# A change to a kernel

A Trainium2 kernel in Tile for eight cores. Each change is traced through the code before it is run; then its result is given, and at the end why.

## The inputs

From the reference program:

~~~python
kernel_name = 'mk_seq_postln_d1_jaxref_r8_6734e9'
~~~

The reference program's inputs, by name, type and shape, before any split over the cores:

~~~text
L0_attn_x: bfloat16 [8, 256, 128]
L0_attn_Wq: bfloat16 [128, 128]
L0_attn_bq: bfloat16 [128]
L0_attn_Wk: bfloat16 [128, 8]
L0_attn_bk: bfloat16 [8]
L0_attn_Wv: bfloat16 [128, 8]
L0_attn_bv: bfloat16 [8]
L0_attn_Wo: bfloat16 [128, 128]
L0_attn_bo: bfloat16 [128]
L0_ffn_g1: bfloat16 [128]
L0_ffn_g2: bfloat16 [128]
L0_ffn_wq: bfloat16 [128, 1024]
L0_ffn_wk: bfloat16 [128, 256]
L0_ffn_wv: bfloat16 [128, 256]
L0_ffn_wo: bfloat16 [1024, 128]
L0_ffn_router_w: bfloat16 [128, 8]
L0_ffn_router_b: bfloat16 [8]
L0_ffn_w1: bfloat16 [8, 128, 256]
L0_ffn_w2: bfloat16 [8, 128, 256]
L0_ffn_w3: bfloat16 [8, 256, 128]
~~~

## The kernel

This version passes the check below. Parts that the changes do not touch are left out, as marked.

~~~python
import numpy as np
import concourse.bass as bass
import concourse.tile as tile
from concourse import mybir
F32 = mybir.dt.float32
F32R = mybir.dt.float32r
BF = mybir.dt.bfloat16
U32 = mybir.dt.uint32
ALU = mybir.AluOpType
ACTF = mybir.ActivationFunctionType
AX = mybir.AxisListType
def input_shard_spec():
    return {"L0_attn_x": (("core_a", "core_b", "hbm"), None, None)}
def _tables():
    t = np.arange(256, dtype=np.float32)
    fr = (1.0 / 10000.0 ** (np.arange(0, 8, 2, dtype=np.float32) / np.float32(8))).astype(np.float32)
    ang = (t[:, None] * fr[None, :]).astype(np.float32)
    s1, c1 = np.sin(ang), np.cos(ang)
    C1 = np.concatenate([c1, -c1], 1).reshape(2, 128, 8).transpose(1, 0, 2).reshape(128, 16)
    S1 = np.concatenate([s1, s1], 1).reshape(2, 128, 8).transpose(1, 0, 2).reshape(128, 16)
    th = (10000.0 ** (-np.arange(0, 64, 2, dtype=np.float32) / 64)).astype(np.float32)
    tk = np.outer(t, th).astype(np.float32)
# ... lines 23 to 25 left out
    iota = np.tile(np.arange(8, dtype=np.float32)[None], (128, 1))
# ... lines 27 to 29 left out
def kernel(tc, ins, outs):
    nc = tc.nc
    out = outs[0]
    A = {k[8:]: v for k, v in ins.items() if k.startswith("L0_attn_")}
# ... lines 34 to 39 left out
    PE, ACT, DVE, POOL = mybir.EngineType.PE, mybir.EngineType.Activation, mybir.EngineType.DVE, mybir.EngineType.Pool
    NV = 128
    with ExitStack() as es:
        cp = es.enter_context(tc.sbuf_pool(name="const", bufs=1))
        wk_ = es.enter_context(tc.sbuf_pool(name="work", bufs=1))
        ppool = es.enter_context(tc.sbuf_pool(name="pp", bufs=4))
        psS = es.enter_context(tc.psum_pool(name="psS", bufs=2))
        psm = es.enter_context(tc.psum_pool(name="psm", bufs=1))
        tiles = {}
        def T(shape, dt, name):
            if name not in tiles:
                tiles[name] = wk_.tile(shape, dt, name=name)
            return tiles[name]
        def bank(i, shape, dt=F32, name="sm"):
            return psm.tile(shape, dt, tag="b%d" % i, name="%s_b%d" % (name, i))
        es.enter_context(tc.manual_schedule(engines={PE, ACT, DVE, POOL}))
        warmt = cp.tile([128, 512], BF, name="warmt")
        nc.vector.memset(warmt[:], 0.0)
        wps = bank(3, [128, 512], name="warm")
        def warm(n, cols=512):
            for _ in range(n):
                nc.tensor.matmul(wps[:, 0:cols], lhsT=warmt[:, 0:128], rhs=warmt[:, 0:cols], start=True, stop=True)
        x_sb = cp.tile([128, 2, 128], BF, name="x_sb")
        nc.sync.dma_start(out=x_sb[:], in_=A["x"].rearrange("o (q p) c -> p (o q) c", p=128))
        wall = cp.tile([128, 144], BF, name="wall")
        ball = cp.tile([1, 144], BF, name="ball")
# ... lines 66 to 71 left out
        sc_sb = cp.tile([128, 40], F32, name="sc_sb")
# ... lines 73 to 76 left out
        wo1 = cp.tile([128, 128], BF, name="wo1")
        nc.sync.dma_start(out=wo1[:], in_=A["Wo"][:, :])
        bob = cp.tile([128, 128], BF, name="bob")
        nc.sync.dma_start(out=bob[:], in_=A["bo"][:].partition_broadcast(128))
        g1 = cp.tile([128, 1], BF, name="g1")
        nc.sync.dma_start(out=g1[:], in_=Fi["g1"][:].unsqueeze(1))
        wk2 = cp.tile([128, 256], BF, name="wk2")
        nc.sync.dma_start(out=wk2[:], in_=Fi["wk"][:, :])
        wq2 = cp.tile([128, 1024], BF, name="wq2")
        nc.sync.dma_start(out=wq2[:], in_=Fi["wq"][:, :])
        tab2 = cp.tile([128, 2, 256], F32, name="tab2")
        nc.sync.dma_start(out=tab2[:], in_=ropec_d[:, :].rearrange("p (a t) -> p a t", a=2))
        wv2 = cp.tile([128, 256], BF, name="wv2")
        nc.sync.dma_start(out=wv2[:], in_=Fi["wv"][:, :])
        wo2 = cp.tile([128, 8, 128], BF, name="wo2")
        nc.sync.dma_start(out=wo2[:], in_=Fi["wo"].rearrange("(k p) d -> p k d", p=128))
        g2 = cp.tile([128, 1], BF, name="g2")
        nc.sync.dma_start(out=g2[:], in_=Fi["g2"][:].unsqueeze(1))
        g2b16 = cp.tile([128, 128], BF, name="g2b16")
        g2b = cp.tile([128, 128], F32, name="g2b")
        nc.sync.dma_start(out=g2b16[:], in_=Fi["g2"][:].partition_broadcast(128))
        rw_b = cp.tile([128, 8], BF, name="rw_b")
        nc.sync.dma_start(out=rw_b[:], in_=Fi["router_w"][:, :])
        rbb = cp.tile([128, 8], BF, name="rbb")
        nc.sync.dma_start(out=rbb[:], in_=Fi["router_b"][:].partition_broadcast(128))
        pid = nc.sync.partition_id()
        rmask = cp.tile([1, 8], F32, name="rmask_sb")
        nc.sync.dma_start(out=rmask[:], in_=rmask_d[bass.ds(pid, 1), :])
        rmb = cp.tile([1, 8, 128], BF, name="rmb")
        w1 = cp.tile([128, 8, 256], BF, name="w1")
        nc.sync.dma_start(out=w1[:], in_=Fi["w1"].rearrange("e d h -> d e h"))
        w2 = cp.tile([128, 8, 256], BF, name="w2")
        nc.sync.dma_start(out=w2[:], in_=Fi["w2"].rearrange("e d h -> d e h"))
        w3 = cp.tile([128, 8, 2, 128], BF, name="w3")
        nc.sync.dma_start(out=w3[:], in_=Fi["w3"].rearrange("e (c p) d -> p e c d", p=128))
        idf = cp.tile([128, 128], F32, name="idf")
        idb = cp.tile([128, 128], BF, name="idb")
        onesb = cp.tile([128, 128], BF, name="onesb")
# ... lines 115 to 118 left out
        utri = cp.tile([128, 128], BF, name="utri")
        ustr = cp.tile([128, 128], BF, name="ustr")
        nc.gpsimd.affine_select(out=utri[:], in_=onesb[:], pattern=[[1, 128]], compare_op=ALU.is_ge, fill=0.0, base=0, channel_multiplier=-1)
        nc.gpsimd.affine_select(out=ustr[:], in_=onesb[:], pattern=[[1, 128]], compare_op=ALU.is_gt, fill=0.0, base=0, channel_multiplier=-1)
        vst = wk_.tile([128, 2, NV], F32R, name="vst")
        vf = wk_.tile([128, 2, 8], F32, name="vf")
# ... lines 125 to 127 left out
        xT = wk_.tile([128, 2, 128], BF, name="xT")
# ... lines 129 to 132 left out
        R = wk_.tile([128, 2, 17, 8], F32, name="R")
        Rb = wk_.tile([128, 2, 17, 8], F32, name="Rb")
# ... lines 135 to 145 left out
        Q32 = wk_.tile([128, 2, 16, 4, 8], BF, name="Q32")
        K32 = wk_.tile([128, 2, 4, 4, 8], BF, name="K32")
# ... lines 148 to 154 left out
        QT = wk_.tile([128, 4, 2, 128], BF, name="QT")
        KT = wk_.tile([128, 2, 128], BF, name="KT")
# ... lines 157 to 173 left out
        wq2s = cp.tile([128, 1024], BF, name="wq2s")
        wk2s = cp.tile([128, 256], BF, name="wk2s")
        g1f = cp.tile([128, 1], F32, name="g1f")
        g2f = cp.tile([128, 1], F32, name="g2f")
        xb = wk_.tile([128, 2, 128], F32, name="xb")
        onesf = cp.tile([1, 128], F32, name="onesf")
        mhalf = cp.tile([128, 2, 1], F32, name="mhalf")
        v2h = wk_.tile([128, 2, 4, 66], F32R, name="v2h")
        nc.vector.memset(v2h[:, :, :, 64:66].bitcast(F32), 1.0)
        nc.vector.memset(mhalf[:], -0.5)
        nc.vector.memset(onesf[:], 1.0)
        def swap_copy(eng, dst, src, h, d):
            dv = dst.rearrange("p (h a d) -> p h a d", a=2, d=d)
            sv = src.rearrange("p (h a d) -> p h a d", a=2, d=d)
            eng.tensor_copy(dv[:, :, 0, :], sv[:, :, 1, :])
            eng.tensor_copy(dv[:, :, 1, :], sv[:, :, 0, :])
        R128 = float(np.sqrt(128.0))
        h2 = wk_.tile([128, 2, 129], F32, name="h2")
        nc.vector.memset(h2[:, :, 128:129], float(np.sqrt(128.0 * 1e-6)))
        ebase = cp.tile([128, 2, 1], F32, name="ebase")
        nc.vector.memset(ebase[:], float(np.e))
        one2 = cp.tile([128, 2, 1], F32, name="one2")
        mone2 = cp.tile([128, 2, 1], F32, name="mone2")
        o1 = wk_.tile([128, 2, 16, 8], F32, name="o1")
        o1w = wk_.tile([128, 2, 16, 16], F32, name="o1w")
        po = [bank(2, [128, 512]), bank(0, [128, 512])]
        def score_chunk(ps, lhs, rhs):
            for kb, lo, hi in ((0, 0, 256), (1, 256, 384)):
                for i in range(2):
                    nc.tensor.matmul(ps[:, i, lo:hi], lhsT=lhs(i, kb), rhs=rhs(i, kb), start=True, stop=True)
        def exp_mask(ps, scale):
            P = ppool.tile([128, 2, 384], F32R, name="P", tag="P")
            nc.scalar.activation(P[:], ps[:, :, 0:384], ACTF.Exp, scale=scale)
            for b in (0, 256):
                pv = P[:, :, b : b + 128]
                nc.gpsimd.affine_select(out=pv, in_=pv.bitcast(F32), pattern=[[0, 2], [1, 128]], compare_op=ALU.is_ge, fill=0.0, base=0, channel_multiplier=-1)
            return P
        Ps = {}
        for s in range(8 + 3):
            if s >= 3:
                P = Ps.pop(s - 3)
                for i in range(2):
                    h = 2 * (s - 3) + i
                    o_ = slice(18 * h, 18 * h + NV)
                    nc.tensor.matmul(po[0][:, o_], lhsT=P[:, i, 0:128], rhs=vst[:, 0, :], start=True, stop=True)
                    nc.tensor.matmul(po[1][:, o_], lhsT=P[:, i, 128:256], rhs=vst[:, 0, :], start=True, stop=False)
                    nc.tensor.matmul(po[1][:, o_], lhsT=P[:, i, 256:384], rhs=vst[:, 1, :], start=False, stop=True)
            if s < 8:
                ps = psS.tile([128, 2, 512], F32, tag="S", name="S")
                def lhs(i, kb, s=s):
                    r = 32 * ((2 * s + i) % 4)
                    return KT[r : r + 32, kb, :]
                def rhs(i, kb, s=s):
                    h = 2 * s + i
                    r = 32 * (h % 4)
                    return QT[r : r + 32, h // 4, kb:2, :].rearrange("p q t -> p (q t)")
                score_chunk(ps, lhs, rhs)
                Ps[s] = exp_mask(ps, float(1.0 / np.sqrt(8.0)))
            if s == 1:
                warm(3)
            if s == 2:
                warm(2)
            if s == 2:
                nc.vector.tensor_copy(g1f[:], g1[:])
                nc.vector.tensor_scalar(out=g2f[:], in0=g2[:], scalar1=R128, scalar2=None, op0=ALU.mult)
                nc.vector.tensor_scalar(out=g2b[:], in0=g2b16[:], scalar1=R128, scalar2=None, op0=ALU.mult)
                nc.vector.tensor_tensor(out=xb[:], in0=x_sb[:], in1=bob[:].unsqueeze(1).to_broadcast([128, 2, 128]), op=ALU.add)
                nc.vector.tensor_copy(rmb[:], rmask[:].unsqueeze(2).to_broadcast([1, 8, 128]))
                nc.vector.memset(one2[:], 1.0)
                nc.vector.memset(mone2[:], -1.0)
                swap_copy(nc.vector, wk2s[:], wk2[:], 4, 32)
                swap_copy(nc.vector, wq2s[:], wq2[:], 16, 32)
        warm(4)
        rec1 = wk_.tile([128, 2, 16, 1], F32, name="rec1")
        pvs = [po[q][:, 0:288].rearrange("p (h d) -> p h d", d=18) for q in range(2)]
        for q in range(2):
            nc.vector.reciprocal(rec1[:, q], pvs[q][:, :, 16:17])
        for q in range(2):
            nc.vector.tensor_tensor(out=o1w[:, q], in0=pvs[q][:, :, 0:16], in1=rec1[:, q].to_broadcast([128, 16, 16]), op=ALU.mult)
        for q in range(2):
            nc.vector.tensor_tensor(out=o1[:, q], in0=o1w[:, q, :, 0:8], in1=o1w[:, q, :, 8:16], op=ALU.add)
        def rsqrt(dst, src):
            nc.gpsimd.tensor_tensor(out=dst, in0=src, in1=mhalf[:], op=ALU.pow)
        def mid1(fast):
            o1h = T([128, 2, 128], BF, name="o1h")
            o1l = T([128, 2, 128], BF, name="o1l")
            h1 = T([128, 2, 128], F32, name="h1")
            pots = [bank(1, [128, 128]), bank(2, [128, 128])]
            pas = bank(0, [128, 2, 128])
            for q in range(2):
                nc.tensor.transpose(pots[q][:], o1[:, q].rearrange("p h d -> p (h d)"), idf[:])
                nc.scalar.copy(o1h[:, q], pots[q][:])
                nc.vector.tensor_tensor(out=o1l[:, q], in0=pots[q][:], in1=o1h[:, q], op=ALU.subtract)
            for q in range(2):
                nc.tensor.matmul(pas[:, q, :], lhsT=o1h[:, q, :], rhs=wo1[:], start=True, stop=False)
                nc.tensor.matmul(pas[:, q, :], lhsT=o1l[:, q, :], rhs=wo1[:], start=False, stop=True)
            if fast:
                warm(6)
            st1 = T([128, 2, 6], F32, name="st1")
            mv1 = T([128, 2, 2], F32, name="mv1")
            nc.vector.tensor_tensor(out=h1[:], in0=pas[:], in1=xb[:], op=ALU.add)
            for q in range(2):
                nc.vector.bn_stats(st1[:, q, :], h1[:, q, :])
# ... lines 277 to 279 left out
            ms1 = T([128, 2, 1], F32, name="ms1")
            nc.vector.tensor_scalar(out=ms1[:], in0=mv1[:, :, 1:2], scalar1=1.0 + 1e-6, scalar2=1e-11, op0=ALU.mult, op1=ALU.add)
            nc.vector.tensor_scalar(out=rs1[:], in0=mv1[:, :, 1:2], scalar1=1e-5, scalar2=None, op0=ALU.add)
            rsqrt(ms1[:], ms1[:])
            rsqrt(rs1[:], rs1[:])
            x1 = T([128, 2, 128], F32, name="x1")
            x1p = T([128, 2, 128], F32, name="x1p")
            xn = T([128, 2, 128], F32, name="xn")
            xnh = T([128, 2, 128], BF, name="xnh")
            xnl = T([128, 2, 128], BF, name="xnl")
            for q in range(2):
                nc.vector.tensor_scalar(out=xn[:, q], in0=h1[:, q], scalar1=mv1[:, q, 0:1], scalar2=ms1[:, q, :], op0=ALU.subtract, op1=ALU.mult)
            pxs = [bank(1, [128, 128]), bank(2, [128, 128])]
            for q in range(2):
                nc.tensor.transpose(pxs[q][:], xn[:, q, :], idf[:])
                nc.scalar.mul(xnh[:, q], pxs[q][:], g1f[:])
                nc.vector.scalar_tensor_tensor(out=xnl[:, q], in0=pxs[q][:], scalar=g1f[:], in1=xnh[:, q], op0=ALU.mult, op1=ALU.subtract)
            if fast:
                warm(2)
            return h1, mv1, rs1, x1, x1p, xnh, xnl
        h1, mv1, rs1, x1, x1p, xnh, xnl = mid1(True)
        xh = xnh[:].rearrange("p q t -> p (q t)")
        xl = xnl[:].rearrange("p q t -> p (q t)")
        v2l = wk_.tile([128, 2, 4, 64], BF, name="v2l")
        v2f = wk_.tile([128, 2, 4, 64], F32, name="v2f")
        pab = [None]
        def proj(wp, wsw, pr=None):
            if pr is None:
                pr = bank(0, [128, 2, 256], name="proj")[:]
            for a, w in enumerate((wp, wsw)):
                nc.tensor.matmul(pr[:, a, :], lhsT=w, rhs=xh, start=True, stop=False)
                nc.tensor.matmul(pr[:, a, :], lhsT=w, rhs=xl, start=False, stop=True)
            return pr
        def rope2(pr, dst):
            ab = ppool.tile([128, 2, 256], F32, name="ab", tag="ab")
            nc.vector.tensor_tensor(out=ab[:], in0=pr, in1=tab2[:], op=ALU.mult)
            nc.vector.tensor_tensor(out=dst, in0=ab[:, 0, :], in1=ab[:, 1, :], op=ALU.add)
        def wcols(w, c):
            return w[:, 128 * c : 128 * c + 128]
        k2T = wk_.tile([128, 2, 256], F32, name="k2T")
        q2T = wk_.tile([128, 8, 256], F32, name="q2T")
        o2 = wk_.tile([128, 2, 16, 64], F32, name="o2")
        rec2 = wk_.tile([128, 2, 16, 1], F32, name="rec2")
        oTh = wk_.tile([128, 8, 256], BF, name="oTh")
        oTl = wk_.tile([128, 8, 256], BF, name="oTl")
        def x1_out():
            for q in range(2):
                nc.gpsimd.tensor_scalar(out=x1[:, q], in0=h1[:, q], scalar1=mv1[:, q, 0:1], scalar2=rs1[:, q, :], op0=ALU.subtract, op1=ALU.mult)
            for q in range(2):
                for b in range(2):
                    nc.sync.dma_start(out=x1p[64 * q : 64 * q + 64, b, :], in_=x1[b::2, q, :])
        fills = [psS.tile([128, 2, 2, 256], F32, tag="S", name="S") for _ in range(2)]
        pk0 = proj(wcols(wk2, 0), wcols(wk2s, 0), fills[0][:, 0])
        pq0 = proj(wcols(wq2, 0), wcols(wq2s, 0), fills[0][:, 1])
        rope2(pk0, k2T[:, 0, :])
        pv = bank(2, [128, 2, 256])
        for q in range(2):
            nc.tensor.matmul(pv[:, q, :], lhsT=xnh[:, q, :], rhs=wv2[:], start=True, stop=False)
            nc.tensor.matmul(pv[:, q, :], lhsT=xnl[:, q, :], rhs=wv2[:], start=False, stop=True)
        rope2(pq0, q2T[:, 0, :])
        pvv = pv[:].rearrange("p q (h d) -> p q h d", h=4)
        nc.scalar.copy(v2h[:, :, :, 0:64], pvv)
        rope2(proj(wcols(wk2, 1), wcols(wk2s, 1), fills[1][:, 0]), k2T[:, 1, :])
        nc.vector.tensor_tensor(out=v2l[:], in0=pvv, in1=v2h[:, :, :, 0:64].bitcast(F32), op=ALU.subtract)
        x1_out()
        def pv_2(P, kvs):
            Pb = P[:].bitcast(BF).rearrange("p i (t two) -> p i t two", two=2)
            po2 = bank(1, [128, 2, 2, 66])
            for i in range(2):
                kvh = kvs[i]
                for q, blks in ((0, ((0, 0),)), (1, ((128, 0), (256, 1)))):
                    for n, (b, kb) in enumerate(blks):
                        nc.tensor.matmul(po2[:, q, i, :], lhsT=P[:, i, b : b + 128], rhs=v2h[:, kb, kvh, :], start=(n == 0), stop=False)
                    for n, (b, kb) in enumerate(blks):
                        nc.tensor.matmul(po2[:, q, i, 0:64], lhsT=Pb[:, i, b : b + 128, 1], rhs=v2l[:, kb, kvh, :], start=False, stop=(n == len(blks) - 1))
            return po2
        pacc = bank(3, [128, 2, 128], name="pacc")
        onescol = cp.tile([128, 1], F32, name="onescol")
        nc.vector.memset(onescol[:], 1.0)
        sfc = wk_.tile([128, 2, 32], F32, name="sfc")
        sfn = wk_.tile([128, 2], F32, name="sfn")
        def safe_count(n, r):
            rv = r[:].rearrange("p q h o -> p (q h o)")
            nc.vector.tensor_scalar(out=sfc[:, n], in0=rv, scalar1=1e-30, scalar2=None, op0=ALU.is_gt)
            nc.vector.scalar_tensor_tensor(out=sfc[:, n], in0=rv, scalar=1e25, in1=sfc[:, n], op0=ALU.is_lt, op1=ALU.mult, accum_out=sfn[:, n : n + 1])
        po2s = {}
        for s in range(1, 8 + 4):
# ... lines 367 to 369 left out
            if 0 <= c < 8:
                ps = psS.tile([128, 2, 512], F32, tag="S", name="S")
                def lhs(i, kb, c=c):
                    return k2T[64 * i : 64 * i + 64, c % 2, 128 * kb : 128 * kb + 128]
                def rhs(i, kb, c=c):
                    return q2T[64 * i : 64 * i + 64, c, 128 * kb : 256]
                score_chunk(ps, lhs, rhs)
                Ps[c] = exp_mask(ps, 0.125)
            c = s - 2
            if 0 <= c < 8:
                P = Ps.pop(c)
                po2 = pv_2(P, [(2 * c + i) % 4 for i in range(2)])
                rec = rec2[:, :, 2 * c : 2 * c + 2, :]
                nc.vector.reciprocal(rec, po2[:, :, :, 64:65])
                if c == 1:
                    safe_count(0, rec1)
                nc.vector.tensor_tensor(out=o2[:, :, 2 * c : 2 * c + 2, :], in0=po2[:, :, :, 0:64], in1=rec.to_broadcast([128, 2, 2, 64]), op=ALU.mult)
            c = s - 3
            if 0 <= c < 8:
                pt2 = bank(0 if c == 7 else 2, [128, 2, 128])
                for q in range(2):
                    nc.tensor.transpose(pt2[:, q, :], o2[:, q, 2 * c : 2 * c + 2, :].rearrange("p h d -> p (h d)"), idf[:])
                pf = pt2[:].rearrange("p q t -> p (q t)")
                nc.scalar.copy(oTh[:, c], pf)
                nc.vector.tensor_tensor(out=oTl[:, c], in0=pf, in1=oTh[:, c], op=ALU.subtract)
            c = s - 4
            if 0 <= c < 8:
                for j in range(2):
                    for n, src in enumerate((oTh, oTl)):
                        w = src[:, c].rearrange("p (t two) -> p two t", two=2)[:, j, :]
                        nc.tensor.matmul(pacc[:, j, :], lhsT=w, rhs=wo2[:, c, :], start=(c == 0 and j == 0 and n == 0), stop=(c == 7 and n == 1), skip_group_check=True)
            if s == 10:
                safe_count(1, rec2)
                pfl = bank(1, [1, 1], name="pfl")
                for n in range(2):
                    nc.tensor.matmul(pfl[:], lhsT=sfn[:, n : n + 1], rhs=onescol[:], start=(n == 0), stop=(n == 1))
                flag = wk_.tile([1, 1], mybir.dt.int32, name="flag")
                nc.vector.tensor_scalar(out=flag[:], in0=pfl[:], scalar1=8192.0, scalar2=None, op0=ALU.is_lt)
        warm2 = bank(1, [128, 512], name="warm2")
        def warmb(n):
            for _ in range(n):
                nc.tensor.matmul(warm2[:], lhsT=warmt[:, 0:128], rhs=warmt[:], start=True, stop=True)
        nc.vector.tensor_tensor(out=h2[:, :, 0:128], in0=pacc[:], in1=x1p[:], op=ALU.add)
        def true_max(lhs, rhs, scale):
            ps = psS.tile([128, 2, 512], F32, tag="S", name="S")
            for qb, kb, lo in ((0, 0, 0), (1, 0, 128), (1, 1, 256)):
                for i in range(2):
                    nc.tensor.matmul(ps[:, i, lo : lo + 128], lhsT=rhs(i, qb), rhs=lhs(i, kb), start=True, stop=True)
            X = T([128, 2, 384], F32, name="Xs")
            nc.scalar.copy(X[:], ps[:, :, 0:384])
            for b in (0, 256):
                xv = X[:, :, b : b + 128]
                nc.gpsimd.affine_select(out=xv, in_=xv, pattern=[[0, 2], [-1, 128]], compare_op=ALU.is_ge, fill=-3e38, base=0, channel_multiplier=1)
            nm = T([128, 2, 2], F32, name="nm")
            rng = (slice(0, 128), slice(128, 384))
            for qb in range(2):
                nc.vector.reduce_max(nm[:, :, qb : qb + 1], X[:, :, rng[qb]], axis=AX.X)
            nc.vector.tensor_scalar(out=nm[:], in0=nm[:], scalar1=-scale, scalar2=None, op0=ALU.mult)
            for i in range(2):
                for qb in range(2):
                    nc.scalar.activation(X[:, i, rng[qb]], X[:, i, rng[qb]], ACTF.Exp, scale=scale, bias=nm[:, i, qb : qb + 1])
            pt_ = psS.tile([128, 2, 512], F32, tag="S", name="S")
            for i in range(2):
                for b in (0, 128, 256):
                    nc.tensor.transpose(pt_[:, i, b : b + 128], X[:, i, b : b + 128], idf[:])
            P = ppool.tile([128, 2, 384], F32R, name="P", tag="P")
            nc.vector.tensor_copy(P[:], pt_[:, :, 0:384])
            return P
        def slow_attention():
            po_s = T([128, 2, 2, 18], F32, name="po_s")
            QTj = T([128, 2, 128], BF, name="QTj")
            with tc.For_i(0, 4, 1) as j:
                nc.vector.tensor_copy(QTj[:], QT[:, bass.ds(j, 1)].rearrange("p o q t -> p (o q) t"))
                for u in range(2):
                    P = true_max(
# ... lines 445 to 470 left out
            hacc = T([128, 2, 128], F32, name="hacc")
            nc.vector.memset(hacc[:], 0.0)
            qt = T([128, 256], F32, name="qt_s")
            oc = T([128, 2, 2, 64], F32, name="oc_s")
            och = T([128, 256], BF, name="och_s")
            ocl = T([128, 256], BF, name="ocl_s")
            with tc.For_i(0, 4, 1) as j:
                for u in range(2):
                    w0 = bass.ds(j * 256 + 128 * u, 128)
                    rope2(proj(wq2[:, w0], wq2s[:, w0]), qt[:])
                    P = true_max(
                        lambda i, kb: k2T[64 * i : 64 * i + 64, u, 128 * kb : 128 * kb + 128],
                        lambda i, qb: qt[64 * i : 64 * i + 64, 128 * qb : 128 * qb + 128],
                        0.125,
# ... lines 485 to 487 left out
                    nc.vector.reciprocal(rc[:], po2[:, :, :, 64:65])
                    nc.vector.tensor_tensor(out=oc[:], in0=po2[:, :, :, 0:64], in1=rc[:].to_broadcast([128, 2, 2, 64]), op=ALU.mult)
                    pt2 = bank(2, [128, 2, 128], name="pt2_s")
                    for q in range(2):
                        nc.tensor.transpose(pt2[:, q, :], oc[:, q].rearrange("p h d -> p (h d)"), idf[:])
                    pf = pt2[:].rearrange("p q t -> p (q t)")
                    nc.scalar.copy(och[:], pf)
                    nc.vector.tensor_tensor(out=ocl[:], in0=pf, in1=och[:], op=ALU.subtract)
                    pa = bank(3, [128, 2, 128], name="pa_s")
                    for jj in range(2):
                        for n, src in enumerate((och, ocl)):
                            w = src[:].rearrange("p (t two) -> p two t", two=2)[:, jj, :]
                            nc.tensor.matmul(pa[:, jj, :], lhsT=w, rhs=wo2[:, bass.ds(j * 2 + u, 1), :].rearrange("p o d -> p (o d)"), start=(n == 0), stop=(n == 1))
                    nc.vector.tensor_tensor(out=hacc[:], in0=hacc[:], in1=pa[:], op=ALU.add)
            nc.vector.tensor_tensor(out=h2[:, :, 0:128], in0=hacc[:], in1=x1p[:], op=ALU.add)
        with tc.If(nc.values_load(flag[0:1, 0:1], min_val=0, max_val=1) == 1):
            slow_attention()
        hv = h2[:, :, 0:128]
        gdum = wk_.tile([1, 1], BF, name="gdum")
        nc.scalar.activation(gdum[:], onesf[0:1, 0:1], ACTF.Gelu)
        phs = bank(0, [128, 2, 128], name="phs")
        for q in range(2):
            nc.tensor.transpose(phs[:, q, :], hv[:, q, :], idf[:])
        warmb(2)
        hTh = wk_.tile([128, 2, 128], BF, name="hTh")
        hTl = wk_.tile([128, 2, 128], BF, name="hTl")
        nc.scalar.mul(hTh[:], phs[:], g2f[:])
        sq = wk_.tile([128, 2, 129], F32, name="sq")
        ms2 = wk_.tile([128, 2, 1], F32, name="ms2")
        for q in range(2):
            nc.vector.scalar_tensor_tensor(out=sq[:, q], in0=h2[:, q], scalar=1.0, in1=h2[:, q], op0=ALU.mult, op1=ALU.mult, accum_out=ms2[:, q])
        rsqrt(ms2[:], ms2[:])
        nc.vector.scalar_tensor_tensor(out=hTl[:], in0=phs[:], scalar=g2f[:], in1=hTh[:], op0=ALU.mult, op1=ALU.subtract)
        pl = bank(2, [128, 2, 8], name="pl")
        for q in range(2):
            nc.tensor.matmul(pl[:, q, :], lhsT=hTh[:, q, :], rhs=rw_b[:], start=True, stop=False)
            nc.tensor.matmul(pl[:, q, :], lhsT=hTl[:, q, :], rhs=rw_b[:], start=False, stop=True)
        lg = wk_.tile([128, 2, 8], F32, name="lg")
        xf = wk_.tile([128, 2, 128], F32, name="xf")
        xfc = wk_.tile([128, 2, 128], BF, name="xfc")
        nc.scalar.mul(xfc[:, 0], hv[:, 0], ms2[:, 0, :])
        nc.vector.tensor_scalar(out=xfc[:, 1], in0=hv[:, 1], scalar1=ms2[:, 1, :], scalar2=None, op0=ALU.mult)
        pxf = bank(3, [128, 2, 128], BF, name="pxf")
# ... lines 531 to 533 left out
        xfb = wk_.tile([128, 256], BF, name="xfb")
# ... lines 535 to 537 left out
        top = wk_.tile([128, 2, 8], F32, name="top")
        idx = wk_.tile([128, 2, 8], U32, name="idx")
# ... lines 540 to 543 left out
        idxf = wk_.tile([128, 2, 2], F32, name="idxf")
        nc.vector.tensor_copy(idxf[:], idx[:, :, 0:2])
        oh = wk_.tile([128, 2, 2, 8], BF, name="oh")
        iob = iota.unsqueeze(1).unsqueeze(1).to_broadcast([128, 2, 2, 8])
        nc.vector.tensor_tensor(out=oh[:], in0=idxf[:].unsqueeze(3).to_broadcast([128, 2, 2, 8]), in1=iob, op=ALU.is_equal)
        hb = wk_.tile([128, 8, 2, 256], BF, name="hb")
        ysb = wk_.tile([128, 8, 2, 128], BF, name="ysb")
        ubs = {}
        def uw(e):
            pu = psS.tile([128, 2, 512], F32, tag="S", name="U")
            for c in range(2):
                for n, w in enumerate((w1, w2)):
                    nc.tensor.matmul(pu[:, n, 256 * c : 256 * c + 256], lhsT=w[:, e, 128 * c : 128 * c + 128], rhs=xfb[:], start=True, stop=True)
            return pu
        def um(e, pu):
            ub = ppool.tile([128, 512], F32, name="ub", tag="ub")
            nc.scalar.copy(ub[:], pu[:, 0, :])
            nc.vector.tensor_tensor(out=ub[:], in0=ub[:], in1=pu[:, 1, :], op=ALU.mult)
            ubs[e] = ub
        def gel(e):
            nc.scalar.activation(hb[:, e], ubs.pop(e)[:].rearrange("p (c t) -> p c t", c=2), ACTF.Gelu)
        def ym(e):
            yp = bank(1 + 2 * (e % 2), [128, 2, 128], name="yp")
            for q in range(2):
                for c in range(2):
                    nc.tensor.matmul(yp[:, q, :], lhsT=hb[:, e, c, 128 * q : 128 * q + 128], rhs=w3[:, e, c, :], start=(c == 0), stop=(c == 1))
            return yp
        ohc = wk_.tile([128, 2, 2, 8], BF, name="ohc")
        nc.vector.tensor_tensor(out=ohc[:, :, 1, :], in0=oh[:, :, 0, :], in1=oh[:, :, 1, :], op=ALU.add)
        nc.vector.tensor_copy(ohc[:, :, 0, :], oh[:, :, 0, :])
        ohf = [ohc[:, q].rearrange("p k e -> p (k e)") for q in range(2)]
        u0 = uw(0)
        um(0, u0)
        u1 = uw(1)
        pc = bank(2, [128, 16], name="pc")
        nc.tensor.matmul(pc[:], lhsT=onesb[:], rhs=ohf[0], start=True, stop=False)
        nc.tensor.matmul(pc[:], lhsT=onesb[:], rhs=ohf[1], start=False, stop=True)
        cnt = wk_.tile([1, 16], BF, name="cnt")
        nc.vector.tensor_copy(cnt[:], pc[0:1, :])
        pos = bank(0, [128, 2, 16], name="pos")
        skip = dict(skip_group_check=True)
        nc.tensor.matmul(pos[:].rearrange("p q f -> p (q f)"), lhsT=warmt[:, 0:128], rhs=warmt[:, 0:32], start=True, stop=False)
        nc.tensor.matmul(pos[:, 0, :], lhsT=utri[:], rhs=ohf[0], start=False, stop=False, **skip)
        nc.tensor.matmul(pos[:, 0, :], lhsT=ustr[:], rhs=ohf[1], start=False, stop=False, **skip)
        nc.tensor.matmul(pos[:, 1, :], lhsT=utri[:], rhs=ohf[0], start=False, stop=False, **skip)
        nc.tensor.matmul(pos[:, 1, :], lhsT=utri[:], rhs=ohf[1], start=False, stop=False, **skip)
        every = wk_.tile([1, 8, 16], BF, name="every")
        with tc.collective(replica_groups=[list(range(8))], shared_outs=[every[:]], sems=1) as cc:
            cc.remote_dma_broadcast_einops(every[:], cnt[:], remote_sem=cc.sems[0], repeat="R p f -> S p R f")
            cc.wait_inc(cc.sems[0], 16, acquire=[every[:]])
        NE = 4
        d01 = wk_.tile([128, 2, 1], F32, name="d01")
        sc = wk_.tile([128, 2, 2], F32, name="sc")
        e01 = wk_.tile([128, 2, 1], F32, name="e01")
        acc = wk_.tile([128, 2, 128], F32, name="acc")
        ohe = wk_.tile([128, 2, 2, 8], F32, name="ohe")
        em = wk_.tile([128, 2, 2, 8], F32, name="em")
        ak = wk_.tile([128, 2, 2], F32, name="ak")
        tm = wk_.tile([128, 2, 2], F32, name="tm")
        mm = wk_.tile([128, 2, 1], F32, name="mm")
        wy = wk_.tile([128, 2, 1], F32, name="wy")
        wx = wk_.tile([128, 2, 1], F32, name="wx")
        iota1 = wk_.tile([128, 8], F32, name="iota1")
        coef = wk_.tile([128, 2, 8], F32, name="coef")
        dg = wk_.tile([128, 2, NE, 128], BF, name="dg")
        idb8 = idb[:].unsqueeze(1).to_broadcast([128, NE, 128])
        f4 = "p q k e -> p (q k e)"
        PT = nc.gpsimd.tensor_tensor
        PT(out=d01[:], in0=top[:, :, 1:2], in1=top[:, :, 0:1], op=ALU.subtract)
        PT(out=e01[:], in0=ebase[:], in1=d01[:], op=ALU.pow)
        PT(out=ohe[:], in0=oh[:], in1=iob, op=ALU.mult)
        PT(out=ohe[:], in0=ohe[:], in1=oh[:], op=ALU.add)
        PT(out=d01[:], in0=e01[:], in1=one2[:], op=ALU.add)
        PT(out=sc[:, :, 0:1], in0=d01[:], in1=mone2[:], op=ALU.pow)
        PT(out=sc[:, :, 1:2], in0=sc[:, :, 0:1], in1=e01[:], op=ALU.mult)
        nc.gpsimd.tensor_scalar(out=iota1[:], in0=iota, scalar1=1.0, scalar2=None, op0=ALU.add)
        PT(out=xf[:], in0=hv, in1=g2b[:].unsqueeze(1).to_broadcast([128, 2, 128]), op=ALU.mult)
        PT(out=acc[:], in0=x1p[:], in1=hv, op=ALU.add)
        yc = None
        def route(n):
            if n == 0:
                for r in range(8):
                    nc.tensor.matmul(pos[:].rearrange("p q f -> p (q f)"), lhsT=rmb[:, r, :], rhs=every[:, r, :].unsqueeze(1).to_broadcast([1, 2, 16]), start=False, stop=(r == 7), **({} if r == 7 else skip))
                nc.vector.scalar_tensor_tensor(out=em[:].rearrange(f4), in0=pos[:].rearrange("p q f -> p (q f)"), scalar=256.0, in1=ohe[:].rearrange(f4), op0=ALU.is_lt, op1=ALU.mult)
            if n == 1:
                nc.vector.reduce_max(ak[:], em[:], axis=AX.X)
            if n == 2:
                nc.vector.scalar_tensor_tensor(out=tm[:], in0=ak[:], scalar=0.0, in1=sc[:], op0=ALU.is_gt, op1=ALU.mult)
                nc.vector.tensor_tensor(out=mm[:], in0=ak[:, :, 0:1], in1=ak[:, :, 1:2], op=ALU.max)
            if n == 3:
                nc.vector.tensor_tensor(out=wy[:], in0=tm[:, :, 0:1], in1=tm[:, :, 1:2], op=ALU.add)
            if n == 4:
                for q in range(2):
                    nc.vector.tensor_scalar(out=coef[:, q, :], in0=iota1[:], scalar1=mm[:, q, :], scalar2=wy[:, q, :], op0=ALU.is_equal, op1=ALU.mult)
                for q in range(2):
                    PT(out=dg[:, q], in0=idb8, in1=coef[:, q, 0:NE].unsqueeze(2).to_broadcast([128, NE, 128]), op=ALU.mult)
                PT(out=wx[:], in0=sc[:, :, 0:1], in1=sc[:, :, 1:2], op=ALU.add)
                PT(out=wx[:], in0=wx[:], in1=wy[:], op=ALU.subtract)
                PT(out=wx[:], in0=wx[:], in1=ms2[:], op=ALU.mult)
        def comb(e):
            for q in range(2):
                nc.tensor.matmul(yc[q][:], lhsT=dg[:, q, e, :], rhs=ysb[:, e, q, :], start=(e == 0), stop=(e == NE - 1))
        un = uw(2)
        um(1, u1)
        gel(0)
        for e in range(1, 9):
            if e + 1 < 8:
                um(e + 1, un)
            if e == 3:
                route(0)
            if e == 4:
                route(2)
            if e + 2 < 8:
                un = uw(e + 2)
            if e < 8:
                gel(e)
            yp = ym(e - 1)
            if e - 1 < NE:
                nc.vector.tensor_copy(ysb[:, e - 1], yp[:])
            else:
                if e - 1 == NE:
                    for q in range(2):
                        nc.vector.scalar_tensor_tensor(out=acc[:, q], in0=xf[:, q], scalar=wx[:, q, :], in1=acc[:, q], op0=ALU.mult, op1=ALU.add)
                for q in range(2):
                    nc.vector.scalar_tensor_tensor(out=acc[:, q], in0=yp[:, q, :], scalar=coef[:, q, e - 1 : e], in1=acc[:, q], op0=ALU.mult, op1=ALU.add)
            if e == 3:
                route(1)
            if e == 4:
                route(3)
                route(4)
            if e == 6:
                yc = [bank(0, [128, 128], name="yc0"), bank(2, [128, 128], name="yc1")]
                for x in range(NE):
                    comb(x)
            if e == 7:
                for q in range(2):
                    nc.vector.tensor_tensor(out=acc[:, q], in0=acc[:, q], in1=yc[q][:], op=ALU.add)
        fin = wk_.tile([128, 2, 128], BF, name="fin")
        st3 = wk_.tile([128, 2, 6], F32, name="st3")
        mv3 = wk_.tile([128, 2, 2], F32, name="mv3")
        rs3 = wk_.tile([128, 2, 1], F32, name="rs3")
        for q in range(2):
            nc.vector.bn_stats(st3[:, q, :], acc[:, q, :])
        for q in range(2):
            nc.vector.bn_aggr(mv3[:, q, :], st3[:, q, :])
        nc.vector.tensor_scalar(out=rs3[:], in0=mv3[:, :, 1:2], scalar1=1e-5, scalar2=None, op0=ALU.add)
        rsqrt(rs3[:], rs3[:])
        for q in range(2):
            nc.vector.tensor_scalar(out=fin[:, q], in0=acc[:, q], scalar1=mv3[:, q, 0:1], scalar2=rs3[:, q, :], op0=ALU.subtract, op1=ALU.mult)
        full = wk_.tile([128, 8, 256], BF, name="full")
        finv = fin[:].rearrange("p q d -> p (q d)")
        with tc.collective(replica_groups=[list(range(8))], shared_outs=[full[:]], sems=1) as cc:
            cc.remote_dma_broadcast_einops(full[:], finv, remote_sem=cc.sems[0], repeat="R p f -> S p R f")
            cc.wait_inc(cc.sems[0], 16, acquire=[full[:]])
        nc.sync.dma_start(out=out.rearrange("r (p two) d -> p r (two d)", two=2), in_=full[:])
~~~

## The check

Each version is built for the chip and then run in the instruction-level simulator with its race detector on. The run must end, and the outputs must be finite and agree with the reference within bounds. A version can fail by a data race, a semaphore race, a deadlock, NaN or inf, wrong values, a read of memory that it has not written, or a refusal by the build. The simulator fills memory that was never written with NaN and refuses most reads of bytes that still belong to an earlier tile. Tile gives a tile its slot at its first write; tiles of one tag take their slots in the order in which the code first writes them, while other ready work may be reordered; a deadlock over slots is found when the kernel is built. The race detector takes semaphore waits and drains, with what follows from them, as order. Queue order serves between TensorE's matmuls and transposes, except in the row-tile case below; on another engine it does not order a compute instruction's write after an earlier compute instruction's read, whatever the distance. It also counts as data races, when nothing orders them, two engines on one PSUM bank and 32-partition quadrant, reads included; two matmuls from different row tiles of one tiling mode into one bank and quadrant; and two Pool instructions in which different Q7 cores both read or both write the same 16 partitions, the cores being counted from each operand's start partition. A wait on an engine's compute instruction covers its earlier compute instructions. Most reads of SBUF or PSUM bytes last written under another tensor's name are refused, padding included.

## Change 1, to the kernel above

~~~diff
--- before.py
+++ after.py
@@ -232,8 +232,6 @@
             if s == 1:
                 warm(3)
             if s == 2:
-                warm(2)
-            if s == 2:
                 nc.vector.tensor_copy(g1f[:], g1[:])
                 nc.vector.tensor_scalar(out=g2f[:], in0=g2[:], scalar1=R128, scalar2=None, op0=ALU.mult)
                 nc.vector.tensor_scalar(out=g2b[:], in0=g2b16[:], scalar1=R128, scalar2=None, op0=ALU.mult)
@@ -243,7 +241,7 @@
                 nc.vector.memset(mone2[:], -1.0)
                 swap_copy(nc.vector, wk2s[:], wk2[:], 4, 32)
                 swap_copy(nc.vector, wq2s[:], wq2[:], 16, 32)
-        warm(4)
+        warm(3)
         rec1 = wk_.tile([128, 2, 16, 1], F32, name="rec1")
         pvs = [po[q][:, 0:288].rearrange("p (h d) -> p h d", d=18) for q in range(2)]
         for q in range(2):
@@ -268,7 +266,7 @@
                 nc.tensor.matmul(pas[:, q, :], lhsT=o1h[:, q, :], rhs=wo1[:], start=True, stop=False)
                 nc.tensor.matmul(pas[:, q, :], lhsT=o1l[:, q, :], rhs=wo1[:], start=False, stop=True)
             if fast:
-                warm(6)
+                warm(11)
             st1 = T([128, 2, 6], F32, name="st1")
             mv1 = T([128, 2, 2], F32, name="mv1")
             nc.vector.tensor_tensor(out=h1[:], in0=pas[:], in1=xb[:], op=ALU.add)
@@ -310,10 +308,10 @@
                 nc.tensor.matmul(pr[:, a, :], lhsT=w, rhs=xh, start=True, stop=False)
                 nc.tensor.matmul(pr[:, a, :], lhsT=w, rhs=xl, start=False, stop=True)
             return pr
-        def rope2(pr, dst):
+        def rope2(pr, dst, eng=nc.vector):
             ab = ppool.tile([128, 2, 256], F32, name="ab", tag="ab")
             nc.vector.tensor_tensor(out=ab[:], in0=pr, in1=tab2[:], op=ALU.mult)
-            nc.vector.tensor_tensor(out=dst, in0=ab[:, 0, :], in1=ab[:, 1, :], op=ALU.add)
+            eng.tensor_tensor(out=dst, in0=ab[:, 0, :], in1=ab[:, 1, :], op=ALU.add)
         def wcols(w, c):
             return w[:, 128 * c : 128 * c + 128]
         k2T = wk_.tile([128, 2, 256], F32, name="k2T")
@@ -331,7 +329,7 @@
         fills = [psS.tile([128, 2, 2, 256], F32, tag="S", name="S") for _ in range(2)]
         pk0 = proj(wcols(wk2, 0), wcols(wk2s, 0), fills[0][:, 0])
         pq0 = proj(wcols(wq2, 0), wcols(wq2s, 0), fills[0][:, 1])
-        rope2(pk0, k2T[:, 0, :])
+        rope2(pk0, k2T[:, 0, :], nc.gpsimd)
         pv = bank(2, [128, 2, 256])
         for q in range(2):
             nc.tensor.matmul(pv[:, q, :], lhsT=xnh[:, q, :], rhs=wv2[:], start=True, stop=False)
@@ -339,7 +337,7 @@
         rope2(pq0, q2T[:, 0, :])
         pvv = pv[:].rearrange("p q (h d) -> p q h d", h=4)
         nc.scalar.copy(v2h[:, :, :, 0:64], pvv)
-        rope2(proj(wcols(wk2, 1), wcols(wk2s, 1), fills[1][:, 0]), k2T[:, 1, :])
+        rope2(proj(wcols(wk2, 1), wcols(wk2s, 1), fills[1][:, 0]), k2T[:, 1, :], nc.gpsimd)
         nc.vector.tensor_tensor(out=v2l[:], in0=pvv, in1=v2h[:, :, :, 0:64].bitcast(F32), op=ALU.subtract)
         x1_out()
         def pv_2(P, kvs):
@@ -391,6 +389,8 @@
                     nc.tensor.transpose(pt2[:, q, :], o2[:, q, 2 * c : 2 * c + 2, :].rearrange("p h d -> p (h d)"), idf[:])
                 pf = pt2[:].rearrange("p q t -> p (q t)")
                 nc.scalar.copy(oTh[:, c], pf)
+                if c == 7:
+                    safe_count(1, rec2)
                 nc.vector.tensor_tensor(out=oTl[:, c], in0=pf, in1=oTh[:, c], op=ALU.subtract)
             c = s - 4
             if 0 <= c < 8:
@@ -398,8 +398,7 @@
                     for n, src in enumerate((oTh, oTl)):
                         w = src[:, c].rearrange("p (t two) -> p two t", two=2)[:, j, :]
                         nc.tensor.matmul(pacc[:, j, :], lhsT=w, rhs=wo2[:, c, :], start=(c == 0 and j == 0 and n == 0), stop=(c == 7 and n == 1), skip_group_check=True)
-            if s == 10:
-                safe_count(1, rec2)
+            if c == 6:
                 pfl = bank(1, [1, 1], name="pfl")
                 for n in range(2):
                     nc.tensor.matmul(pfl[:], lhsT=sfn[:, n : n + 1], rhs=onescol[:], start=(n == 0), stop=(n == 1))
@@ -409,7 +408,7 @@
         def warmb(n):
             for _ in range(n):
                 nc.tensor.matmul(warm2[:], lhsT=warmt[:, 0:128], rhs=warmt[:], start=True, stop=True)
-        nc.vector.tensor_tensor(out=h2[:, :, 0:128], in0=pacc[:], in1=x1p[:], op=ALU.add)
+        warmb(2)
         def true_max(lhs, rhs, scale):
             ps = psS.tile([128, 2, 512], F32, tag="S", name="S")
             for qb, kb, lo in ((0, 0, 0), (1, 0, 128), (1, 1, 256)):
@@ -493,15 +492,16 @@
                     pf = pt2[:].rearrange("p q t -> p (q t)")
                     nc.scalar.copy(och[:], pf)
                     nc.vector.tensor_tensor(out=ocl[:], in0=pf, in1=och[:], op=ALU.subtract)
-                    pa = bank(3, [128, 2, 128], name="pa_s")
+                    pa = bank(0, [128, 2, 128], name="pa_s")
                     for jj in range(2):
                         for n, src in enumerate((och, ocl)):
                             w = src[:].rearrange("p (t two) -> p two t", two=2)[:, jj, :]
                             nc.tensor.matmul(pa[:, jj, :], lhsT=w, rhs=wo2[:, bass.ds(j * 2 + u, 1), :].rearrange("p o d -> p (o d)"), start=(n == 0), stop=(n == 1))
                     nc.vector.tensor_tensor(out=hacc[:], in0=hacc[:], in1=pa[:], op=ALU.add)
-            nc.vector.tensor_tensor(out=h2[:, :, 0:128], in0=hacc[:], in1=x1p[:], op=ALU.add)
+            nc.vector.tensor_copy(pacc[:], hacc[:])
         with tc.If(nc.values_load(flag[0:1, 0:1], min_val=0, max_val=1) == 1):
             slow_attention()
+        nc.vector.tensor_tensor(out=h2[:, :, 0:128], in0=pacc[:], in1=x1p[:], op=ALU.add)
         hv = h2[:, :, 0:128]
         gdum = wk_.tile([1, 1], BF, name="gdum")
         nc.scalar.activation(gdum[:], onesf[0:1, 0:1], ACTF.Gelu)
@@ -573,8 +573,6 @@
         nc.vector.tensor_copy(ohc[:, :, 0, :], oh[:, :, 0, :])
         ohf = [ohc[:, q].rearrange("p k e -> p (k e)") for q in range(2)]
         u0 = uw(0)
-        um(0, u0)
-        u1 = uw(1)
         pc = bank(2, [128, 16], name="pc")
         nc.tensor.matmul(pc[:], lhsT=onesb[:], rhs=ohf[0], start=True, stop=False)
         nc.tensor.matmul(pc[:], lhsT=onesb[:], rhs=ohf[1], start=False, stop=True)
@@ -587,11 +585,13 @@
         nc.tensor.matmul(pos[:, 0, :], lhsT=ustr[:], rhs=ohf[1], start=False, stop=False, **skip)
         nc.tensor.matmul(pos[:, 1, :], lhsT=utri[:], rhs=ohf[0], start=False, stop=False, **skip)
         nc.tensor.matmul(pos[:, 1, :], lhsT=utri[:], rhs=ohf[1], start=False, stop=False, **skip)
+        um(0, u0)
+        u1 = uw(1)
         every = wk_.tile([1, 8, 16], BF, name="every")
         with tc.collective(replica_groups=[list(range(8))], shared_outs=[every[:]], sems=1) as cc:
             cc.remote_dma_broadcast_einops(every[:], cnt[:], remote_sem=cc.sems[0], repeat="R p f -> S p R f")
             cc.wait_inc(cc.sems[0], 16, acquire=[every[:]])
-        NE = 4
+        NE = 5
         d01 = wk_.tile([128, 2, 1], F32, name="d01")
         sc = wk_.tile([128, 2, 2], F32, name="sc")
         e01 = wk_.tile([128, 2, 1], F32, name="e01")
@@ -603,6 +603,8 @@
         mm = wk_.tile([128, 2, 1], F32, name="mm")
         wy = wk_.tile([128, 2, 1], F32, name="wy")
         wx = wk_.tile([128, 2, 1], F32, name="wx")
+        xw = wk_.tile([128, 2, 128], F32, name="xw")
+        nwx = wk_.tile([128, 2, 1], F32, name="nwx")
         iota1 = wk_.tile([128, 8], F32, name="iota1")
         coef = wk_.tile([128, 2, 8], F32, name="coef")
         dg = wk_.tile([128, 2, NE, 128], BF, name="dg")
@@ -619,6 +621,10 @@
         nc.gpsimd.tensor_scalar(out=iota1[:], in0=iota, scalar1=1.0, scalar2=None, op0=ALU.add)
         PT(out=xf[:], in0=hv, in1=g2b[:].unsqueeze(1).to_broadcast([128, 2, 128]), op=ALU.mult)
         PT(out=acc[:], in0=x1p[:], in1=hv, op=ALU.add)
+        PT(out=wx[:], in0=sc[:, :, 0:1], in1=sc[:, :, 1:2], op=ALU.add)
+        PT(out=wx[:], in0=wx[:], in1=ms2[:], op=ALU.mult)
+        PT(out=xw[:], in0=xf[:], in1=wx[:].to_broadcast([128, 2, 128]), op=ALU.mult)
+        PT(out=acc[:], in0=acc[:], in1=xw[:], op=ALU.add)
         yc = None
         def route(n):
             if n == 0:
@@ -637,9 +643,7 @@
                     nc.vector.tensor_scalar(out=coef[:, q, :], in0=iota1[:], scalar1=mm[:, q, :], scalar2=wy[:, q, :], op0=ALU.is_equal, op1=ALU.mult)
                 for q in range(2):
                     PT(out=dg[:, q], in0=idb8, in1=coef[:, q, 0:NE].unsqueeze(2).to_broadcast([128, NE, 128]), op=ALU.mult)
-                PT(out=wx[:], in0=sc[:, :, 0:1], in1=sc[:, :, 1:2], op=ALU.add)
-                PT(out=wx[:], in0=wx[:], in1=wy[:], op=ALU.subtract)
-                PT(out=wx[:], in0=wx[:], in1=ms2[:], op=ALU.mult)
+                nc.vector.scalar_tensor_tensor(out=nwx[:], in0=wy[:], scalar=-1.0, in1=ms2[:], op0=ALU.mult, op1=ALU.mult)
         def comb(e):
             for q in range(2):
                 nc.tensor.matmul(yc[q][:], lhsT=dg[:, q, e, :], rhs=ysb[:, e, q, :], start=(e == 0), stop=(e == NE - 1))
@@ -650,9 +654,9 @@
             if e + 1 < 8:
                 um(e + 1, un)
             if e == 3:
-                route(0)
+                route(1)
             if e == 4:
-                route(2)
+                route(3)
             if e + 2 < 8:
                 un = uw(e + 2)
             if e < 8:
@@ -661,21 +665,21 @@
             if e - 1 < NE:
                 nc.vector.tensor_copy(ysb[:, e - 1], yp[:])
             else:
-                if e - 1 == NE:
-                    for q in range(2):
-                        nc.vector.scalar_tensor_tensor(out=acc[:, q], in0=xf[:, q], scalar=wx[:, q, :], in1=acc[:, q], op0=ALU.mult, op1=ALU.add)
                 for q in range(2):
                     nc.vector.scalar_tensor_tensor(out=acc[:, q], in0=yp[:, q, :], scalar=coef[:, q, e - 1 : e], in1=acc[:, q], op0=ALU.mult, op1=ALU.add)
+            if e == 2:
+                route(0)
             if e == 3:
-                route(1)
+                route(2)
             if e == 4:
-                route(3)
                 route(4)
-            if e == 6:
+            if e == 5:
+                for q in range(2):
+                    nc.vector.scalar_tensor_tensor(out=acc[:, q], in0=xf[:, q], scalar=nwx[:, q, :], in1=acc[:, q], op0=ALU.mult, op1=ALU.add)
+            if e == 7:
                 yc = [bank(0, [128, 128], name="yc0"), bank(2, [128, 128], name="yc1")]
                 for x in range(NE):
                     comb(x)
-            if e == 7:
                 for q in range(2):
                     nc.vector.tensor_tensor(out=acc[:, q], in0=acc[:, q], in1=yc[q][:], op=ALU.add)
         fin = wk_.tile([128, 2, 128], BF, name="fin")
@@ -692,7 +696,12 @@
             nc.vector.tensor_scalar(out=fin[:, q], in0=acc[:, q], scalar1=mv3[:, q, 0:1], scalar2=rs3[:, q, :], op0=ALU.subtract, op1=ALU.mult)
         full = wk_.tile([128, 8, 256], BF, name="full")
         finv = fin[:].rearrange("p q d -> p (q d)")
-        with tc.collective(replica_groups=[list(range(8))], shared_outs=[full[:]], sems=1) as cc:
-            cc.remote_dma_broadcast_einops(full[:], finv, remote_sem=cc.sems[0], repeat="R p f -> S p R f")
-            cc.wait_inc(cc.sems[0], 16, acquire=[full[:]])
-        nc.sync.dma_start(out=out.rearrange("r (p two) d -> p r (two d)", two=2), in_=full[:])
+        halves = [full[0:64], full[64:128]]
+        outv = out.rearrange("r (p two) d -> p r (two d)", two=2)
+        with tc.collective(replica_groups=[list(range(8))], shared_outs=halves, sems=2) as cc:
+            for n in range(2):
+                cc.remote_dma_broadcast_einops(halves[n], finv[64 * n : 64 * n + 64], remote_sem=cc.sems[n], repeat="R p f -> S p R f")
+            for n in range(2):
+                cc.wait_inc(cc.sems[n], 16, acquire=[halves[n]])
+        for n in range(2):
+            (nc.sync if n == 0 else nc.scalar).dma_start(out=outv[64 * n : 64 * n + 64], in_=halves[n])
~~~

### Trace

1. The hunks in order.
 - a: `warm(2)` at s==2 goes, `warm(4)` becomes `warm(3)`, `warm(6)` becomes `warm(11)`; tile `wps`, tag b3.
 - b: `rope2` gains `eng`; the second add of k2T[:,0] and k2T[:,1] goes to `nc.gpsimd`; `ab` in SBUF.
 - c: `safe_count(1, rec2)` moves into the c==7 transpose block; `pfl` (b1) is now guarded by `c == 6`.
 - d: `warmb(2)` is added after the definition of `warmb` (tile `warm2`, b1); the h2 add moves after the If.
 - e: in `slow_attention`, `pa` goes from b3 to b0, and the last add becomes a copy of `hacc` into `pacc` (b3).
 - f: `um(0,u0)` and `u1 = uw(1)` move below the `pos` matmuls.
 - g: NE goes from 4 to 5; new `xw`, `nwx`; wx split in two.
 - h: the route steps move; yc and comb move to e==7.
 - i: the last collective is split into two 64-partition halves with two semaphores, and the store into two DMAs.

2. Hunk a. All `warm` matmuls write `wps` on TensorE with start=True. The last call is `warm(2)` in `mid1(True)`, before `pacc = bank(3, ...)` is written. The printed `mid1` calls it only `if fast:`. The tile is therefore done before pacc takes b3.

3. Hunk b. Is the Pool operand legal? The PSUM read `in0=pr` stays on `nc.vector`; Pool reads `ab[:, 0, :]` and `ab[:, 1, :]`, SBUF, and writes k2T, SBUF. The Trainium skill (GPSIMD engine) bars Pool only from PSUM. Tile adds the DVE to Pool wait on `ab` and the Pool to PE wait on k2T. `ab` has four slots. The operands start at partition 0, so each Q7 core keeps to its own 16 partitions.

4. Hunk c, with numbers. In the loop `range(1, 12)`, the c = s-3 block has c==7 at s=10; rec2's last pair is written where s-2==7, at s=9. So `safe_count(1, rec2)` reads a full rec2. sfn[:,0] came from c==1 of the s-2 block, at s=3. Then c = s-4 = 6 also falls at s=10, after the count, so `pfl` reads both columns of sfn. `pfl` takes b1 after the po2 of c=7 is read at s=9, and `flag` is its last reader.

5. Hunk d, the life of `warm2`. `warm2 = bank(1, [128, 512], name="warm2")` is one tile object, and both printed calls of `warmb` write it. Formerly its only printed write was the `warmb(2)` after the phs transposes, past the If; its slot was taken there. Now the first write is the new call directly after the definition, before the If. The later `warmb(2)` is untouched by the diff. From the first call to the later one, warm2 holds tag b1, and `psm` has bufs=1: one slot.

6. Does anything between those two calls need b1? Between them stands `with tc.If(...): slow_attention()`. Lines 445-470 and 485-487 are left out, but the printed lines after 487 read `po2[:, :, :, 64:65]` and `po2[:, :, :, 0:64]` just after P comes from `true_max`. The one printed producer of such a tile is `pv_2`, whose line is `po2 = bank(1, [128, 2, 2, 66])`. `mid1` also has a `fast` argument whose only printed call is True; its `pots` and `pxs` open with `bank(1, [128, 128])`, and a False call would belong to the left-out part. The exact call is unseen, yet the printed reads of po2 leave little else.

7. Following the slot: po2 inside the If is a new tile of tag b1, and its first write is a TensorE matmul. It needs warm2 released. The release depends on all of warm2's accessors, which include the two matmuls of the later `warmb(2)`. Those are on TensorE, in code after the If, and PE is under `manual_schedule`, so they stay behind the If's matmuls. po2 waits for warm2; warm2's last write waits for the If to end. That is a cycle. The If is scheduled whether or not the flag is 1 at run time, so an untaken branch does not help. A slot deadlock is found when the kernel is built.

8. Could a release happen between the two calls because nothing reads warm2? The tile is never read, but its later write is an access to the same tile object, made through the same closure. A second tile would need another `bank(1, ...)` call, and `warmb` makes none. The cycle stands.

9. Hunks d and e, on b3 and b0. pacc now lives through the If, read by the moved h2 add; the `pa` that would have claimed b3 is on b0. In the j,u loop, proj's b0 tile is read by `rope2` before `pa` is written, and `pa` is read by the hacc add before the next trip's proj, so b0 turns over. Whether the left-out lines touch b3 cannot be seen. The VectorE write of pacc is fp32 into PSUM, which is legal.

10. Hunk f: PE order becomes u0, pc, pos, u1. Tag S has two slots, and `um(0)` frees u0's; u1 takes the other. `cnt` still comes before the collective.

11. Hunks g and h. e==2 runs route(0), e==3 routes 1 and 2, e==4 routes 3 and 4: the order of the data. pos (b0) is last read at e==2. nwx is made at e==4 and used at e==5. ysb[:,4] is copied at e==5; comb at e==7 reads ysb 0..4 and dg with NE=5. Experts 5, 6, 7 go through coef at e=6, 7, 8. The sum xf·(sc0+sc1)·ms2 − xf·wy·ms2 equals the old xf·wx. wx's inputs sc and ms2 are written earlier. Bytes per partition grow by 1024 for xw and 512 for dg, with nwx beside them.

12. Hunk i. Each half has its own semaphore, waited to 16, so one half's increments cannot stand in for the other's; that agrees with the Trainium skill (DMA), which wants one semaphore per in-flight buffer. `fin` is complete before either send. Each store reads a half after its acquire.

13. Weighing: the routing, Pool and collective edits close on their lines. The early `warmb(2)` makes one b1 tile straddle the If, whose slow path claims b1 too. On every schedule that keeps TensorE's written order this is a slot cycle, met at build time before any run. The remaining doubt is the left-out call that makes po2. Forecast: a deadlock over slot b1.

Verdict before the run: it deadlocks (chance of passing: 9 in 100).

### Result

The version deadlocked.

~~~text
concourse.bass_interp.DeadlockException: Deadlock detected!
Tile sm_b1_959 (needed by I-856, BassTileConditionalBlock from kernel.py::502) is waiting for a slot of tag 'b1' of pool 'psm' (bufs=1); all of that tag's slots are held by warm2_b1_839.
If the tiles on a line above must be live at the same time, raise bufs= for their tag or give some of them another tag.
Core 0, ins I-1167, InstTensorTensor from kernel.py::504 deadlocked waiting for instruction I-1166, InstTensorCopy from kernel.py::501 to complete in instruction I-1167
Core 0, ins I-1167, InstTensorTensor from kernel.py::504 deadlocked waiting for instruction I-1019, InstDMACopy from kernel.py::328 to complete in instruction I-1167
Core 0, ins I-1167, InstTensorTensor from kernel.py::504 deadlocked waiting for instruction I-1016, InstDMACopy from kernel.py::328 to complete in instruction I-1167
Core 0, ins I-1167, InstTensorTensor from kernel.py::504 deadlocked waiting for instruction I-856, BassTileConditionalBlock from kernel.py::502 to start in instruction I-1167
Core 0, ins I-1169, InstActivation from kernel.py::507 deadlocked waiting for instruction I-856, BassTileConditionalBlock from kernel.py::502 to start in instruction I-1169
Core 0, ins I-1171, InstMatmult from kernel.py::510 deadlocked waiting for instruction I-1167, InstTensorTensor from kernel.py::504 to complete in instruction I-1171
Core 0, ins I-1171, InstMatmult from kernel.py::510 deadlocked waiting for instruction I-1000, InstMatmult from kernel.py::308 to start in instruction I-1171
Core 0, ins I-1171, InstMatmult from kernels/kernel.p
~~~

## Trying a fix

Step 7 found this fault: the message's held slot `warm2_b1_839` is the tile opened before the `warmb` calls, and `sm_b1_959`, needed by conditional block I-856, is a default-named `bank(1, ...)` tile inside the If. Each call needs its own tile.

~~~diff
--- before.py
+++ after.py
@@ -405,6 +405,6 @@
                 flag = wk_.tile([1, 1], mybir.dt.int32, name="flag")
                 nc.vector.tensor_scalar(out=flag[:], in0=pfl[:], scalar1=8192.0, scalar2=None, op0=ALU.is_lt)
-        warm2 = bank(1, [128, 512], name="warm2")
         def warmb(n):
+            warm2 = bank(1, [128, 512], name="warm2")
             for _ in range(n):
                 nc.tensor.matmul(warm2[:], lhsT=warmt[:, 0:128], rhs=warmt[:], start=True, stop=True)
~~~

The early call's tile ends with its two matmuls, so tag b1 is free for the If; the later call opens a second tile after it. No tile count live at once grows, and the space of b1 is unchanged. The risk is a second fault hidden by the build's stop: a left-out line on b3 while `pacc` crosses the If, or the split collective. The message lists b1 alone. Chance of passing: 85 in 100.

The patched version passed the check.

The run confirms that a separate tile per `warmb` call closes the slot cycle; nothing was run on a chip. The patch cures the fault and gives up no part of the change: both `warmb(2)` calls stay. A second `bank(1, ...)` tile opened just after the If would serve as well. No run tested the other hunks alone.

## Why change 1 failed

The deciding rules are the stated check's, that a tile takes its slot at its first write, and Tile's, that the slot is released only after every accessor, that an If is scheduled as one unit, and that PE under `manual_schedule` keeps its written order. Before the change, the one printed `warmb` call stood after the If, so `warm2` first took its slot there and held nothing while the block ran.

On a chip. The build stops while the instructions are being ordered, so no program exists and nothing reaches a chip.

The trace in hindsight. The forecast was right. Steps 5, 7 and 8 decided it and hold.

Step 6 rested partly on left-out lines: it took `pv_2`'s `po2` as the block's b1 tile. The default name in the message fits `po2`, but would also fit `pots` or `pxs` of a `mid1` call. The need for b1 inside the If is settled. The failed build did not test the closings of steps 9 to 12; the patched version, which keeps those edits, passes the check with them together.

To carry over. When one tile is written before an If and accessed again after it, and the later access has to stay behind the block, as on PE under `manual_schedule` here, check whether the block needs a slot of the same tag: the tile keeps its slot across the block, so the tag must have another slot free for the block, which with bufs=1 it has not. Where the contents need not survive the block, a separate tile for each side lets the slot go before it.
